# Order of the output stores and residual loads in the SP queue's steady-state schedule

A Trainium2 kernel in raw Bass, reviewed for correctness before it was run.

## The reference

~~~python
import numpy as np
import jax
import jax.numpy as jnp
def _softmax(x, axis=-1):
    return jax.nn.softmax(x, axis=axis)
def _gelu(x):
    return jax.nn.gelu(x, approximate=True)
def _silu(x):
    return jax.nn.silu(x)
def _sigmoid(x):
    return jax.nn.sigmoid(x)
def _layernorm(x, axis=-1, eps=1e-05):
    m = jnp.mean(x, axis=axis, keepdims=True)
    v = jnp.var(x, axis=axis, keepdims=True)
    return (x - m) / jnp.sqrt(v + eps)
def _scatter_add(tgt, idx, src, axis=0):
    return tgt.at[idx].add(src)
def _segment_sum(src, seg, n):
    return jax.ops.segment_sum(src, seg, n)
kernel_name = 'mk_xattn_seq_d1_seqx_r2_e184a8'
def setup_inputs(seed: int=0):
    np.random.seed(seed)
    _w = jnp.asarray
    def _rec_inputs():
        import jax
        import jax.numpy as jnp
        _rk = jax.random.key(seed)
        x = -0.0001108 + 0.9999 * jax.random.normal(jax.random.fold_in(_rk, 1), (2, 2048, 640), jnp.float32)
        _lenS = 2048 - jax.random.randint(jax.random.fold_in(_rk, 7), (2,), 0, max(1, 2048 // 4) + 1, jnp.int32)
        _lenS2 = 154 - jax.random.randint(jax.random.fold_in(_rk, 8), (2,), 0, max(1, 154 // 4) + 1, jnp.int32)
        _ctx_2048P = jax.random.normal(jax.random.fold_in(_rk, 11), (2, 16, 1024), jnp.float32)
        _ctx_2048c = jax.random.dirichlet(jax.random.fold_in(_rk, 511), 0.3 * jnp.ones((16,), jnp.float32), (2, 154))
        _ctx_2048t = jnp.einsum('bsk,bkd->bsd', _ctx_2048c, _ctx_2048P)
        _ctx_2048t = _ctx_2048t * jax.lax.rsqrt(jnp.mean(jnp.square(_ctx_2048t)) + 1e-12) * 0.953939
        ctx_2048 = -0.000395056 + 1.00006 * (_ctx_2048t + 0.3 * jax.random.normal(jax.random.fold_in(_rk, 611), (2, 154, 1024), jnp.float32))
        return (x, ctx_2048)
    x, ctx_2048 = _rec_inputs()
    def _L0_xattn_setup():
        import jax, jax.numpy as jnp
        import numpy as np
        NUM_HEADS = 20
        TEXT_LEN = 77
        IP_SCALE = 1.0
        def _attend(q, k, v, sm_scale):
            scores = jnp.einsum('bhsd,bhld->bhsl', q, k) * sm_scale
            probs = jax.nn.softmax(scores, axis=-1)
            return jnp.einsum('bhsl,bhld->bhsd', probs, v)
        def _split_heads(x, h):
            b, s, c = x.shape
            return x.reshape(b, s, h, c // h).transpose(0, 2, 1, 3)
        def _merge_heads(x):
            b, h, s, d = x.shape
            return x.transpose(0, 2, 1, 3).reshape(b, s, h * d)
        key = jax.random.key(seed)
        ks = jax.random.split(key, 8)
        B, S, C, CC, L = (8, 2048, 640, 1024, TEXT_LEN + 4)
        sd_q = 1.0 / np.sqrt(C)
        sd_kv = 1.0 / np.sqrt(CC)
        return {'hidden_states': jax.random.normal(ks[0], (B, S, C), jnp.float32), 'encoder_hidden_states': jax.random.normal(ks[1], (B, L, CC), jnp.float32), 'Wq': jax.random.normal(ks[2], (C, C), jnp.float32) * sd_q, 'Wk': jax.random.normal(ks[3], (C, CC), jnp.float32) * sd_kv, 'Wv': jax.random.normal(ks[4], (C, CC), jnp.float32) * sd_kv, 'Wk_ip': jax.random.normal(ks[5], (C, CC), jnp.float32) * sd_kv, 'Wv_ip': jax.random.normal(ks[6], (C, CC), jnp.float32) * sd_kv, 'Wo': jax.random.normal(ks[7], (C, C), jnp.float32) * sd_q, 'bo': jnp.zeros((C,), jnp.float32)}
    _L0_xattn_all = _L0_xattn_setup()
    _L0_xattn_in = {k: v for k, v in _L0_xattn_all.items() if k in ('Wq', 'Wk', 'Wv', 'Wk_ip', 'Wv_ip', 'Wo', 'bo')}
    del _L0_xattn_all
    return {'x': x, 'ctx_2048': ctx_2048, 'L0_xattn_Wq': _L0_xattn_in['Wq'], 'L0_xattn_Wk': _L0_xattn_in['Wk'], 'L0_xattn_Wv': _L0_xattn_in['Wv'], 'L0_xattn_Wk_ip': _L0_xattn_in['Wk_ip'], 'L0_xattn_Wv_ip': _L0_xattn_in['Wv_ip'], 'L0_xattn_Wo': _L0_xattn_in['Wo'], 'L0_xattn_bo': _L0_xattn_in['bo']}
def reference(x, ctx_2048, L0_xattn_Wq, L0_xattn_Wk, L0_xattn_Wv, L0_xattn_Wk_ip, L0_xattn_Wv_ip, L0_xattn_Wo, L0_xattn_bo):
    import jax
    import jax.numpy as jnp
    def _L0_xattn_ref(hidden_states, encoder_hidden_states, Wq, Wk, Wv, Wk_ip, Wv_ip, Wo, bo):
        import jax, jax.numpy as jnp
        import numpy as np
        NUM_HEADS = 20
        TEXT_LEN = 77
        IP_SCALE = 1.0
        def _attend(q, k, v, sm_scale):
            scores = jnp.einsum('bhsd,bhld->bhsl', q, k) * sm_scale
            probs = jax.nn.softmax(scores, axis=-1)
            return jnp.einsum('bhsl,bhld->bhsd', probs, v)
        def _split_heads(x, h):
            b, s, c = x.shape
            return x.reshape(b, s, h, c // h).transpose(0, 2, 1, 3)
        def _merge_heads(x):
            b, h, s, d = x.shape
            return x.transpose(0, 2, 1, 3).reshape(b, s, h * d)
        residual = hidden_states
        B, S, C = hidden_states.shape
        H = NUM_HEADS
        D = C // H
        sm_scale = 1.0 / jnp.sqrt(jnp.asarray(D, hidden_states.dtype))
        text = encoder_hidden_states[:, :TEXT_LEN, :]
        ip = encoder_hidden_states[:, TEXT_LEN:, :]
        q = _split_heads(hidden_states @ Wq.T, H)
        k = _split_heads(text @ Wk.T, H)
        v = _split_heads(text @ Wv.T, H)
        out_text = _merge_heads(_attend(q, k, v, sm_scale))
        k_ip = _split_heads(ip @ Wk_ip.T, H)
        v_ip = _split_heads(ip @ Wv_ip.T, H)
        out_ip = _merge_heads(_attend(q, k_ip, v_ip, sm_scale))
        out = out_text + IP_SCALE * out_ip
        out = out @ Wo.T + bo
        return out + residual
    x = _L0_xattn_ref(x, ctx_2048, L0_xattn_Wq, L0_xattn_Wk, L0_xattn_Wv, L0_xattn_Wk_ip, L0_xattn_Wv_ip, L0_xattn_Wo, L0_xattn_bo)
    return x
_drawn_inputs = setup_inputs
def setup_inputs(seed=0):
    import zlib
    import numpy as np
    out = dict(_drawn_inputs(seed))
    spreads = {'L0_xattn_bo': (0.0, 0.1)}
    factors = {}
    for name, (base, spread) in spreads.items():
        noise = np.random.default_rng([zlib.crc32(name.encode()), seed]).standard_normal(out[name].shape)
        drawn = base * np.exp(spread * noise) if base else spread * noise
        out[name] = jnp.asarray(drawn.astype(out[name].dtype))
    for name, factor in factors.items():
        out[name] = (out[name] * factor).astype(out[name].dtype)
    return out
~~~

## The kernel before

This version passed the check below.

Parts that the change does not touch are left out, as marked.

~~~python
from contextlib import ExitStack
import numpy as np
import concourse.bass as bass
from concourse import mybir
ACT = mybir.ActivationFunctionType
ALU = mybir.AluOpType
AXIS = mybir.AxisListType
F32 = mybir.dt.float32
F32R = mybir.dt.float32r
P = 128
BATCHES, SEQ, C, CTX_C = 2, 2048, 640, 1024
HEADS, KEYS, BRANCHES = 20, 77, 2
D = C // HEADS
SCALE = float(np.float32(1.0) / np.sqrt(np.float32(D)))
GROUP = P // D
GROUPS = C // P
CTX_CHUNKS = CTX_C // P
N = 256
SUB = N // P
TILES = BATCHES * SEQ // N
STEPS = TILES // BATCHES
UNITS = TILES * GROUPS
BLK = BRANCHES * KEYS
SHIFT_ROW = 3 * D
STACK = SHIFT_ROW + BRANCHES
PASSES = 3
STEPS_OF_PRODUCT = PASSES * GROUPS
MAX_ITEMS = GROUP + 1
SPREAD_LAG = 5
OUT_LAG = 10
STORE_LAG = 11
HALF = D // 2
WARM_UP = 7
PIECES = [(0, 1), (1, 2), (2, 4), (4, 6), (6, 8)]
DMA = 16
class Unit:
    def __init__(self, t, c):
        carry, c = divmod(c, GROUPS * BATCHES)
        self.t, self.c = t + carry, c
        self.batch, self.g = divmod(c, GROUPS)
        self.slot = c % 2
        self.fixed = isinstance(self.t, int)
    def plus(self, k):
        return Unit(self.t, self.c + k)
    def tile_plus(self, k):
        return Unit(self.t, self.c - self.g + k * GROUPS)
    def number(self, scale=1, plus=0):
        return self.t * (GROUPS * BATCHES * scale) + (self.c * scale + plus)
    def tile(self, scale=1, plus=0):
        return self.t * (BATCHES * scale) + (self.batch * scale + plus)
    def uses_of_slot(self, scale=1):
        return self.t * (GROUPS * BATCHES // 2 * scale) + (self.c // 2 + 1) * scale
    def exists(self):
        return not self.fixed or 0 <= self.t < STEPS
def wait(eng, sem, value):
    if not isinstance(value, int) or value > 0:
        eng.wait_ge(sem, value)
def build(nc, x_d, ctx_d, wq_d, wk_d, wv_d, wo_d, bo_d, out_d):
    with ExitStack() as stack:
        def sbuf(name, shape, dt=F32, scope=stack):
            return scope.enter_context(nc.sbuf_tensor(name, shape, dt))
        def psum(name):
            return stack.enter_context(nc.psum_tensor(name, [P, 512], F32))
        def sem(name):
            return stack.enter_context(nc.semaphore(name))
        wq_hi = sbuf("wq_hi", [P, GROUPS, C], F32R)
        wo_hi = sbuf("wo_hi", [P, GROUPS, C], F32R)
        with ExitStack() as raw:
            wq_raw = sbuf("wq_raw", [P, GROUPS, C], scope=raw)
            wo_raw = sbuf("wo_raw", [P, GROUPS, C], scope=raw)
        wq_lo = sbuf("wq_lo", [P, GROUPS, C], F32R)
        wo_lo = sbuf("wo_lo", [P, GROUPS, C], F32R)
        k_stack = sbuf("k_stack", [P, BRANCHES, HEADS, BATCHES, KEYS], F32R)
        k_heads = sbuf("k_heads", [P, GROUPS, BATCHES, BRANCHES, KEYS], F32R)
        v = sbuf("v", [P, BRANCHES, BATCHES, C])
        bo = sbuf("bo", [P, GROUPS])
        ident = sbuf("ident", [P, P])
        sum_first = sbuf("sum_first", [P, D])
        sum_one = sbuf("sum_one", [P, 2 * D])
        low_rows = sbuf("low_rows", [P, 1])
        spread = sbuf("spread", [P, GROUPS, GROUP, D], F32R)
        x_raw = sbuf("x_raw", [P, GROUPS, N])
        x_hi = sbuf("x_hi", [P, BATCHES, GROUPS, N], F32R)
        x_lo = sbuf("x_lo", [P, BATCHES, GROUPS, N], F32R)
        q_hi = sbuf("q_hi", [P, 2, N], F32R)
        q_stack = sbuf("q_stack", [P, 2, GROUP, N], F32R)
        row_max = sbuf("row_max", [P, 2, BRANCHES, GROUP, SUB])
        max_rows = sbuf("max_rows", [BRANCHES * SUB * GROUP, 2, P], F32R)
        with ExitStack() as before:
            stage = [sbuf(f"stage{i}", [P, CTX_CHUNKS * C], scope=before) for i in range(BRANCHES)]
            ctx = sbuf("ctx", [P, BRANCHES, CTX_CHUNKS, BATCHES, KEYS], scope=before)
        probs = sbuf("probs", [P, GROUP, BRANCHES * N])
        scaled = sbuf("scaled", [P, 2, BRANCHES * N])
        attn_hi = sbuf("attn_hi", [P, BATCHES, GROUPS, N], F32R)
        pv_sb = sbuf("pv_sb", [P, GROUPS, BRANCHES * N])
        attn_lo = sbuf("attn_lo", [P, BATCHES, GROUPS, N], F32R)
        res = sbuf("res", [P, GROUPS, N])
        inv = sbuf("inv", [P, BRANCHES * N])
        inv_parts = sbuf("inv_parts", [P, BRANCHES * N], F32R)
        y = sbuf("y", [P, 2, N])
        v_chan = [stage[0][:, (GROUP + 2) * BRANCHES * N + br * GROUPS * BATCHES * KEYS:][:, 0:GROUPS * BATCHES * KEYS]
                  .rearrange("p (g n) -> p g n", g=GROUPS) for br in range(BRANCHES)]
        q_ps = psum("q_ps")
        x_ps = psum("x_ps")
        a_ps = [psum("a_ps0"), psum("a_ps1")]
        b_ps = [psum("b_ps0"), psum("b_ps1")]
        pv_ps = psum("pv_ps")
        sum_ps = psum("sum_ps")
        x_loaded = sem("x_loaded")
        wq_loaded, wo_loaded = sem("wq_loaded"), sem("wo_loaded")
        bo_loaded = sem("bo_loaded")
        ctx_loaded = [[sem(f"ctx_loaded{br}_{n}") for n in range(len(PIECES))] for br in range(BRANCHES)]
        wk_loaded = [[sem(f"wk_loaded{br}_{n}") for n in range(len(PIECES))] for br in range(BRANCHES)]
        wv_loaded = [[sem(f"wv_loaded{br}_{n}") for n in range(len(PIECES))] for br in range(BRANCHES)]
        wq_hi_done, wq_lo_done = sem("wq_hi_done"), sem("wq_lo_done")
        wo_hi_done, wo_lo_done = sem("wo_hi_done"), sem("wo_lo_done")
        consts = sem("consts")
        low_rows_done = sem("low_rows_done")
        shift_done = sem("shift_done")
        rows_picked = sem("rows_picked")
        k_acc = sem("k_acc")
        k_hi_done = sem("k_hi_done")
        k_lo_done = sem("k_lo_done")
        k_copied = [sem(f"k_copied{n}") for n in range(2)]
        v_acc = sem("v_acc")
        v_kept = [sem(f"v_kept{n}") for n in range(2)]
        v_turned = sem("v_turned")
        v_done = [sem(f"v_done{n}") for n in range(2)]
        v_zeroed = sem("v_zeroed")
        probs_zeroed = sem("probs_zeroed")
        x_hi_done, x_lo_done = sem("x_hi_done"), sem("x_lo_done")
        q_acc = sem("q_acc")
        q_hi_done = sem("q_hi_done")
        q_top_done = sem("q_top_done")
        q_low_done = sem("q_low_done")
        q_third = [sem(f"q_third{s}") for s in range(2)]
        max_ready, max_turned_over = sem("max_ready"), sem("max_turned_over")
        first_max_ready = sem("first_max_ready")
        max_read = sem("max_read")
        max_in = [sem(f"max_in{s}") for s in range(2)]
        b_ready, b_drained = sem("b_ready"), sem("b_drained")
        pv_ready = sem("pv_ready")
        pv_drained = sem("pv_drained")
        inv_done = sem("inv_done")
        sums_ready = sem("sums_ready")
        inv_spread = sem("inv_spread")
        out_ready = sem("out_ready")
        scaled_done = sem("scaled_done")
        y_done = sem("y_done")
        y_added = sem("y_added")
        last_added = sem("last_added")
        attn_done = sem("attn_done")
        attn_hi_done, attn_lo_done = sem("attn_hi_done"), sem("attn_lo_done")
        res_loaded = [sem(f"res_loaded{m}") for m in range(GROUPS)]
        stored = sem("stored")
        INV_STEPS = BRANCHES + 2
        K_ITEMS = BRANCHES * GROUPS
        max_banks = [*b_ps, *a_ps]
        k_banks = [a_ps, b_ps]
        v_banks = [[pv_ps, sum_ps], b_ps]
        turn_banks = [x_ps, pv_ps, sum_ps]
        def group_cols(g):
            return slice(g // 2 * BATCHES * KEYS, (g // 2 + 1) * BATCHES * KEYS)
        LAST = Unit(STEPS - 1, GROUPS)
        last_out = [x_ps, pv_ps, x_ps, pv_ps, x_ps, *a_ps, *b_ps, q_ps]
        LAST_CHUNKS = [LAST.plus(m) for m in range(-GROUPS, GROUPS)]
        def last_place(c):
            return x_raw[:, c.g, :] if c.number() >= LAST.number() else res[:, c.g, :]
        block = stack.enter_context(nc.Block())
        def stages(emit, peeled=1):
            def pair(t):
                for c in range(GROUPS * BATCHES):
                    emit(Unit(t, c))
            for t in range(peeled):
                pair(t)
            with emit.engine.Fori(peeled, STEPS - 1) as t:
                pair(t)
            pair(STEPS - 1)
        @block.sync
        def _(sp):
            def pieces(weights, br, loaded, parts=range(len(PIECES)), with_ctx=False):
                w = stage[br][:].rearrange("p (k c) -> p k c", k=CTX_CHUNKS)
                for n in parts:
                    first, end = PIECES[n]
                    if with_ctx:
                        sp.dma_start(ctx[:, br, first:end], ctx_d[:, br, first:end]).then_inc(ctx_loaded[br][n], DMA)
                    sp.dma_start(w[:, first:end], weights[br, :, first:end]).then_inc(loaded[br][n], DMA)
            pieces(wk_d, 0, wk_loaded, with_ctx=True)
            pieces(wk_d, 1, wk_loaded, with_ctx=True)
            sp.wait_ge(k_acc, 1)
            pieces(wv_d, 0, wv_loaded, range(3))
            sp.dma_start(wq_raw[:], wq_d).then_inc(wq_loaded, DMA)
            pieces(wv_d, 0, wv_loaded, range(3, 4))
            sp.dma_start(x_raw[:], x_d[0, 0]).then_inc(x_loaded, DMA)
            pieces(wv_d, 0, wv_loaded, range(4, len(PIECES)))
            sp.dma_start(bo[:], bo_d).then_inc(bo_loaded, DMA)
            sp.wait_ge(k_acc, 2)
            pieces(wv_d, 1, wv_loaded)
            sp.dma_start(wo_raw[:], wo_d).then_inc(wo_loaded, DMA)
            sp.wait_ge(x_lo_done, 1)
            sp.dma_start(x_raw[:], x_d[0, 1]).then_inc(x_loaded, DMA)
            def maxima(u):
                wait(sp, max_read, u.number(MAX_ITEMS, MAX_ITEMS))
                sp.dma_start(q_stack[SHIFT_ROW:STACK, u.slot].bitcast(F32),
                             max_rows[:, u.slot, :].bitcast(F32)).then_inc(max_in[u.slot], DMA)
            def store(c):
                wait(sp, y_added, c.number(1, 1))
                sp.dma_start(out_d[c.t, c.batch, :, c.g, :], res[:, c.g, :]).then_inc(stored, DMA)
            def load_residual(c):
                wait(sp, stored, c.number(DMA, (1 - GROUPS) * DMA))
                if c.fixed and c.number() == 0:
                    sp.wait_ge(v_acc, BRANCHES)
                sp.dma_start(res[:, c.g, :], x_d[c.t, c.batch, :, c.g, :]).then_inc(res_loaded[c.g], DMA)
            def third_block(u):
                wait(sp, q_top_done, u.number(1, 1))
                sp.dma_start(q_stack[2 * D:3 * D, u.slot].bitcast(F32),
                             q_stack[0:D, u.slot].bitcast(F32)).then_inc(q_third[u.slot], DMA)
            def emit(u):
                ahead = u.tile_plus(2)
                if u.plus(1).exists():
                    maxima(u.plus(1))
                if u.plus(GROUPS - STORE_LAG - 1).exists():
                    load_residual(u.plus(GROUPS - STORE_LAG - 1))
                if u.plus(-STORE_LAG).exists():
                    store(u.plus(-STORE_LAG))
                if u.g == 2 and ahead.exists():
                    wait(sp, x_lo_done, u.tile(1, 2))
                    sp.dma_start(x_raw[:], x_d[ahead.t, ahead.batch]).then_inc(x_loaded, DMA)
                if u.plus(2).exists():
                    third_block(u.plus(2))
            third_block(Unit(0, 0))
            maxima(Unit(0, 0))
            third_block(Unit(0, 1))
            emit.engine = sp
            stages(emit, 2)
            load_residual(LAST.plus(-2))
            store(LAST.plus(GROUPS - STORE_LAG))
            load_residual(LAST.plus(-1))
            for n, c in enumerate(LAST_CHUNKS):
                sp.wait_ge(last_added, n + 1)
                sp.dma_start(out_d[c.t, c.batch, :, c.g, :], last_place(c)).then_inc(stored, DMA)
            sp.wait_ge(stored, TILES * GROUPS * DMA)
        @block.gpsimd
        def _(pool):
            nc.gpsimd.memset(ident[:], 0.0).then_inc(consts, 1)
            pool.wait_ge(consts, 1)
            nc.gpsimd.affine_select(out=ident[:], in_=ident[:], compare_op=ALU.not_equal, fill=1.0, base=0,
                                    pattern=[[-1, P]], channel_multiplier=1).then_inc(consts, 1)
            nc.gpsimd.memset(sum_one[:], 0.0).then_inc(consts, 1)
            nc.gpsimd.memset(sum_first[:], 1.0).then_inc(consts, 1)
            pool.wait_ge(consts, 4)
            nc.gpsimd.memset(sum_one[:, D - 1:2 * D:HALF], 1.0).then_inc(consts, 1)
            for c in (0, HALF):
                nc.gpsimd.memset(sum_first[:, c + 1:c + GROUPS], 0.0).then_inc(consts, 1)
            nc.gpsimd.memset(spread[:].bitcast(F32), 0.0).then_inc(consts, 1)
            for step, row in enumerate((0, HALF)):
                pool.wait_ge(consts, 8 + step)
                nc.gpsimd.affine_select(out=spread[:], in_=spread[:], compare_op=ALU.not_equal, fill=1.0, base=-row,
                                        pattern=[[-1, GROUPS], [-D, GROUP], [0, D]],
                                        channel_multiplier=1).then_inc(consts, 1)
            def split_x(u):
                wait(pool, x_hi_done, u.tile(1, 1))
                nc.gpsimd.tensor_tensor(x_lo[:, u.batch], x_raw[:], x_hi[:, u.batch].bitcast(F32),
                                        ALU.subtract).then_inc(x_lo_done, 1)
            def add_branches(u):
                wait(pool, scaled_done, u.number(1, 1))
                s = u.slot
                nc.gpsimd.tensor_tensor(scaled[:, s, 0:N], scaled[:, s, 0:N], scaled[:, s, N:2 * N],
                                        ALU.add).then_inc(attn_done, 1)
            def attn_low(u):
                wait(pool, attn_hi_done, u.number(1, 1))
                nc.gpsimd.tensor_tensor(attn_lo[:, u.batch, u.g, :], scaled[:, u.slot, 0:N],
                                        attn_hi[:, u.batch, u.g, :].bitcast(F32), ALU.subtract).then_inc(attn_lo_done, 1)
            def add_residual(c):
                wait(pool, y_done, c.number(1, 1))
                wait(pool, res_loaded[c.g], c.tile(DMA, DMA))
                nc.gpsimd.tensor_tensor(res[:, c.g, :], y[:, c.slot, :], res[:, c.g, :], ALU.add).then_inc(y_added, 1)
            def emit(u):
                ahead, norm, chunk = u.tile_plus(1), u.plus(-SPREAD_LAG), u.plus(-OUT_LAG)
                if norm.plus(-1).exists():
                    if u.g == 1:
                        add_branches(norm.plus(-1))
                    attn_low(norm.plus(-1))
                if norm.exists() and u.g != 0:
                    add_branches(norm)
                if u.g == 1 and ahead.exists() and not (u.fixed and u.number() == 1):
                    split_x(ahead)
                if chunk.exists():
                    add_residual(chunk)
            split_x(Unit(0, 0))
            split_x(Unit(0, GROUPS))
            emit.engine = pool
            stages(emit)
            attn_low(LAST.plus(-1))
            add_branches(LAST)
            for g in range(GROUPS):
                if g + 1 < GROUPS:
                    add_branches(LAST.plus(g + 1))
                attn_low(LAST.plus(g))
        @block.scalar
        def _(act):
            def q_high(u):
                wait(act, q_acc, u.number(1, 1))
                wait(act, max_ready, u.number(1, -1))
                wait(act, q_low_done, u.number(1, -1))
                nc.scalar.activation(q_hi[:, u.slot, :], q_ps[:, 0:N], ACT.Copy).then_inc(q_hi_done, 1)
            def q_top(u):
                wait(act, b_ready, u.number(GROUP, -GROUP))
                wait(act, q_hi_done, u.number(1, 1))
                for j in range(GROUP):
                    done = nc.scalar.activation(q_stack[0:D, u.slot, j, :],
                                                q_hi[j * D:(j + 1) * D, u.slot, :].bitcast(F32), ACT.Copy)
                done.then_inc(q_top_done, 1)
            def exp(u, j):
                wait(act, b_ready, u.number(GROUP, j + 1))
                if j == 0:
                    wait(act, pv_ready, u.number())
                nc.scalar.activation(probs[0:KEYS, j, :], b_ps[j % 2][0:KEYS, :], ACT.Exp).then_inc(b_drained, 1)
            def keep_pv(u):
                wait(act, pv_ready, u.number(1, 1))
                wait(act, scaled_done, u.number(1, 1 - SPREAD_LAG))
                nc.scalar.activation(pv_sb[:, u.g, :], pv_ps[:], ACT.Copy).then_inc(pv_drained, 1)
            def split_x(u):
                wait(act, x_loaded, u.tile(DMA, DMA))
                wait(act, q_acc, u.number(1, -GROUPS))
                nc.scalar.activation(x_hi[:, u.batch], x_raw[:], ACT.Copy).then_inc(x_hi_done, 1)
            def add_bias(c):
                wait(act, out_ready, c.number(1, 1))
                nc.scalar.activation(y[:, c.slot, :], x_ps[:, 0:N], ACT.Identity, bias=bo[:, c.g:c.g + 1]).then_inc(y_done, 1)
            def attn_high(u):
                wait(act, attn_done, u.number(1, 1))
                nc.scalar.activation(attn_hi[:, u.batch, u.g, :], scaled[:, u.slot, 0:N], ACT.Copy).then_inc(attn_hi_done, 1)
            def emit(u):
                ahead, nxt = u.tile_plus(2), u.plus(2)
                norm, chunk = u.plus(-1 - SPREAD_LAG), u.plus(-OUT_LAG)
                exp(u, 0)
                exp(u, 1)
                if u.plus(-1).exists():
                    keep_pv(u.plus(-1))
                exp(u, 2)
                if norm.exists() and u.g != 1:
                    attn_high(norm)
                exp(u, 3)
                if nxt.exists():
                    q_high(nxt)
                    q_top(nxt)
                if norm.exists() and u.g == 1:
                    attn_high(norm)
                if chunk.exists():
                    add_bias(chunk)
                if u.g == GROUPS - 1 and ahead.exists():
                    split_x(ahead)
                if u.fixed and u.number() == 0:
                    split_x(Unit(0, GROUPS))
                if u.fixed and u.number() in range(GROUPS):
                    weight_high(wo_hi[:, u.g], wo_raw[:, u.g], wo_loaded, wo_hi_done)
            def weight_high(hi, raw, loaded, done):
                act.wait_ge(loaded, DMA)
                nc.scalar.activation(hi, raw, ACT.Copy).then_inc(done, 1)
            def keys_high(item):
                br, g = divmod(item, GROUPS)
                act.wait_ge(k_acc, br + 1)
                if g >= 2:
                    act.wait_ge(k_lo_done, item - 1)
                nc.scalar.activation(k_heads[:, g, :, br, :],
                                     k_banks[br][g % 2][:, group_cols(g)].rearrange("p (b n) -> p b n", b=BATCHES),
                                     ACT.Copy, scale=SCALE).then_inc(k_hi_done, 1)
            def keys_top(item):
                br, g = divmod(item, GROUPS)
                act.wait_ge(k_hi_done, item + 1)
                for j in range(GROUP):
                    nc.scalar.activation(k_stack[0:D, br, g * GROUP + j],
                                         k_heads[j * D:(j + 1) * D, g, :, br, :].bitcast(F32),
                                         ACT.Copy).then_inc(k_copied[0], 1)
            def keep_v(br):
                act.wait_ge(v_acc, br + 1)
                nc.scalar.activation(v_chan[br][:, 0::2],
                                     v_banks[br][0][:, 0:3 * BATCHES * KEYS].rearrange("p (g n) -> p g n", g=3),
                                     ACT.Copy).then_inc(v_kept[0], 1)
            def place_v(item):
                br, g = divmod(item, GROUPS)
                act.wait_ge(v_turned, item + 1)
                nc.scalar.activation(v[0:KEYS, br, :, g * P:(g + 1) * P],
                                     turn_banks[item % 3][0:KEYS, 0:BATCHES * P].rearrange("p (b c) -> p b c", b=BATCHES),
                                     ACT.Copy).then_inc(v_done[0], 1)
            act.wait_ge(consts, 2)
            act.wait_ge(shift_done, 1)
            for br in range(BRANCHES):
                nc.scalar.activation(k_stack[SHIFT_ROW:STACK, br], k_stack[SHIFT_ROW:STACK, br].bitcast(F32), ACT.Copy,
                                     scale=ident[SHIFT_ROW:STACK, SHIFT_ROW + br:SHIFT_ROW + br + 1]).then_inc(rows_picked, 1)
            text_items, ip_items = range(GROUPS), range(GROUPS, K_ITEMS)
            for item in text_items:
                keys_high(item)
            for item in text_items:
                keys_top(item)
            for item in ip_items:
                keys_high(item)
            weight_high(wq_hi[:], wq_raw[:], wq_loaded, wq_hi_done)
            split_x(Unit(0, 0))
            for item in ip_items:
                keys_top(item)
            keep_v(0)
            q_high(Unit(0, 0))
            q_top(Unit(0, 0))
            act.wait_ge(v_zeroed, 1)
            for item in range(0, GROUPS, 2):
                place_v(item)
            keep_v(1)
            q_high(Unit(0, 1))
            for item in range(GROUPS + 1, K_ITEMS, 2):
                place_v(item)
            q_top(Unit(0, 1))
            act.wait_ge(probs_zeroed, 1)
            act.wait_ge(bo_loaded, DMA)
            emit.engine = act
            stages(emit)
            keep_pv(LAST.plus(GROUPS - 1))
            for g in range(-1, GROUPS):
                attn_high(LAST.plus(g))
        @block.vector
        def _(dve):
            nc.vector.memset(k_stack[SHIFT_ROW:STACK].bitcast(F32), -1.0).then_inc(shift_done, 1)
            nc.vector.memset(v[64:P], 0.0).then_inc(v_zeroed, 1)
            dve.wait_ge(consts, 2)
            nc.vector.tensor_reduce(low_rows[:], ident[:].rearrange("p (j d) -> p j d", j=GROUP)[:, :, HALF:], AXIS.XY,
# ... lines 426 to 448 left out
            def invert_branch(u, br):
                wait(dve, sums_ready, u.tile(1, 1))
                half = slice(br * N, (br + 1) * N)
                nc.vector.reciprocal(inv[:, half], sum_ps[:, half]).then_inc(inv_done, 1)
            def split_inverse(u):
                wait(dve, inv_spread, u.number())
                wait(dve, inv_done, u.tile(INV_STEPS, BRANCHES))
                nc.vector.tensor_copy(inv_parts[:], inv[:]).then_inc(inv_done, 1)
                wait(dve, inv_done, u.tile(INV_STEPS, BRANCHES + 1))
# ... lines 458 to 465 left out
            def finish_last(n):
                c = LAST_CHUNKS[n]
                dve.wait_ge(out_ready, c.number(1, 1))
                if c.number() < LAST.number():
                    dve.wait_ge(res_loaded[c.g], c.tile(DMA, DMA))
# ... lines 471 to 568 left out
        def _(pe):
            LAST_CHUNK = PASSES * (GROUPS - 1)
# ... lines 571 to 574 left out
            def project_q(u, first=0, end=STEPS_OF_PRODUCT):
# ... lines 576 to 578 left out
                if first == 0:
                    if u.g == 0:
                        wait(pe, x_lo_done, u.tile(1, 1))
# ... lines 582 to 623 left out
            def row_sums(u):
                if not u.plus(2).exists():
                    wait(pe, b_drained, u.number(GROUP, GROUP))
                if u.g == 0:
                    wait(pe, inv_done, u.tile(INV_STEPS, BRANCHES - INV_STEPS))
# ... lines 629 to 650 left out
            def spread_inverse(u):
                if u.g == 0:
                    wait(pe, inv_done, u.tile(INV_STEPS, INV_STEPS))
# ... lines 654 to 675 left out
            def end_last_tiles():
                def spread_last(g):
                    if g == 0:
                        pe.wait_ge(inv_done, LAST.tile(INV_STEPS, INV_STEPS))
# ... lines 680 to 807 left out
def kernel(x, ctx_2048, L0_xattn_Wq, L0_xattn_Wk, L0_xattn_Wv, L0_xattn_Wk_ip, L0_xattn_Wv_ip, L0_xattn_Wo, L0_xattn_bo):
# ... lines 809 to 825 left out
    args = [nc.dram_tensor(name, a.shape, mybir.dt.from_np(a.dtype), kind="ExternalInput").ap()
            for name, a in arrays.items()]
    out = nc.dram_tensor("y_out", (STEPS, BATCHES, P, GROUPS, N), F32, kind="ExternalOutput").ap()
# ... lines 829 to 832 left out
~~~

## The change

In each unit of the SP instruction stream, the finished chunk is now sent to DRAM before the residual of a later chunk is requested. The output of chunk `u-11` then leaves as soon as `y_added` allows. It no longer sits behind `load_residual`, whose own wait is on an earlier store. The load for chunk `u-7` follows, still guarded by its wait on `stored`, and its data is not needed until several units later.

~~~diff
--- before.py
+++ after.py
@@ -218,12 +218,12 @@
             def emit(u):
                 ahead = u.tile_plus(2)
                 if u.plus(1).exists():
                     maxima(u.plus(1))
+                if u.plus(-STORE_LAG).exists():
+                    store(u.plus(-STORE_LAG))
                 if u.plus(GROUPS - STORE_LAG - 1).exists():
                     load_residual(u.plus(GROUPS - STORE_LAG - 1))
-                if u.plus(-STORE_LAG).exists():
-                    store(u.plus(-STORE_LAG))
                 if u.g == 2 and ahead.exists():
                     wait(sp, x_lo_done, u.tile(1, 2))
                     sp.dma_start(x_raw[:], x_d[ahead.t, ahead.batch]).then_inc(x_loaded, DMA)
                 if u.plus(2).exists():
~~~

## The check

The check is the build for the chip, then a run in the instruction-level simulator with its race detector on. The run must end, and the outputs must be finite and agree with the reference within bounds. The ways it can end:

A. it passes
B. a data race: two accesses to the same memory (SBUF, PSUM or DRAM) that nothing orders, a PSUM bank conflict among them
C. a semaphore race: a wait that different increments can meet, or an increment or clear that is not ordered with a wait and can change what the wait sees
D. deadlock or hang: instructions wait on each other for ever, whether the build finds the cycle, the simulator stops, or the run times out
E. NaN or inf turns up in an output or on the way
F. wrong values: finite, but they differ from the reference by more than the check allows
G. a read of memory that was never written or still holds another tile's data, or an access out of bounds
H. the build refuses the kernel: no space, an operand or instruction that the hardware rules do not allow, or a check of the builder such as low-precision accumulation
I. the chip stops the program with an error

## The review, before the run

The change swaps two calls in the SP `emit`. The buffer concerned is `res`, with five slots indexed by `c.g`, and the semaphore is `stored`, shared by every output store.

**Who touches `res`.** `load_residual(c)` writes `res[:, c.g, :]` by DMA. Pool's `add_residual(c)` updates it in place, and `store(c)` reads it by DMA. The load for `c` overwrites the slot of chunk `c-5`, so it must come after `store(c-5)` has finished reading. The only wait for that is `wait(sp, stored, c.number(DMA, (1 - GROUPS) * DMA))`, which is `stored >= 16*(c-4)`.

**Counts.** In `emit(u)` the load is for `c = u-7`, so the wait is `stored >= 16*(u-11)`. Nominally that covers stores 0 to `u-12`, and `u-12` is the chunk whose slot is reused.

- Old order: exactly stores 0 to `u-12` had been issued at the wait. The total that could arrive was `16*(u-11)`, so only full completion of all of them could meet it.
- New order: `store(u-11)` is issued first, so up to `16*(u-10)` can arrive. The wait can now be met partly by increments of the newer store.

First case: at `u=11`, `store(0)` is issued and `load_residual(4)` has threshold 0, so it does not wait. At `u=12`, `store(1)` is issued, then `load_residual(5)` waits for `stored >= 16` with 32 increments outstanding or arrived. Chunk 5 reuses slot 0, which `store(0)` reads. Either store, or a mix of their per-engine increments, can supply the 16.

**Does anything else order the two stores?** `store(1)` waits for `y_added >= 2`, which follows Pool's add of chunk 1. That depends on `y_done` and `res_loaded[1]`, and neither depends on completion of `store(0)`. In steady state the previous unit's load waited only for `16*(u-12)`, nominally stores up to `u-13`. Thus `u-12` and `u-11` may be in flight together.

Sharing the SP queue does not close the gap. The Trainium skill's DMA page says that completion is not FIFO per issuing engine. It also says that two in-flight DMAs sharing one semaphore let a threshold pass before the earlier one has landed. The rest of the kernel respects this, with one semaphore per piece (`wk_loaded`), per slot (`max_in`, `q_third`) and per group (`res_loaded`).

Simulated timing may well let store `u-12` finish first, so finite values could come out right. A detector that works by ordering should still object to the ambiguous wait. An overwrite of `res` under a store would be a data race, but the ambiguous semaphore is the more direct report.

**Checked and found safe.**
- Deadlock: `store(u-11)` needs Pool's add from its unit `u-1` and a residual requested at SP's `emit(u-4)`. The delayed load `u-7` is first needed at Pool's unit `u+3`. `maxima(u+1)` still comes first and `third_block(u+2)` still follows both calls.
- Tail: after `emit(79)`, `load_residual(73)` waits for 69 stores with 69 issued. Then `store(69)` is issued and `load_residual(74)` waits for 70 of 70. Both waits are exact.
- Final stores: ten chunks bring the total to 80 stores, and the last wait is `TILES * GROUPS * DMA` = 1280, the full total.
- `x_raw`: its reload is still guarded by `x_lo_done` and is not moved.
- First residual: `load_residual(0)` keeps its `v_acc` wait.
- Shapes, dtypes, PSUM banks, numerics and allocation are unchanged.

**Least trust:** the `stored` wait in `load_residual`, now reached with one store more issued than it counts.

Chances: A 8%, B 9%, C 79%, D 1%, E 0.5%, F 1%, G 0.5%, H 0.5%, I 0.5%.

Forecast: C.

## The result

The version failed with a semaphore race.

~~~text
SemaphoreRace: SP (I-161) waits for semaphore $189 stored >= 16, which can be met by SP (I-152) (incremented it to 16) and also by SP (I-159) (incremented it to 32): on hardware the wait may pass after either.
~~~

## The repair

A later version passed the same check. Against the failing version:

~~~diff
--- before.py
+++ after.py
@@ -197,38 +197,39 @@
             sp.wait_ge(k_acc, 2)
             pieces(wv_d, 1, wv_loaded)
             sp.dma_start(wo_raw[:], wo_d).then_inc(wo_loaded, DMA)
             sp.wait_ge(x_lo_done, 1)
             sp.dma_start(x_raw[:], x_d[0, 1]).then_inc(x_loaded, DMA)
             def maxima(u):
                 wait(sp, max_read, u.number(MAX_ITEMS, MAX_ITEMS))
                 sp.dma_start(q_stack[SHIFT_ROW:STACK, u.slot].bitcast(F32),
                              max_rows[:, u.slot, :].bitcast(F32)).then_inc(max_in[u.slot], DMA)
+            out_tiles = out_d.rearrange("s b p g n -> (s b) p g n")
             def store(c):
                 wait(sp, y_added, c.number(1, 1))
-                sp.dma_start(out_d[c.t, c.batch, :, c.g, :], res[:, c.g, :]).then_inc(stored, DMA)
+                sp.dma_start(out_tiles[c.tile(), :, c.g, :], res[:, c.g, :]).then_inc(stored, DMA)
             def load_residual(c):
                 wait(sp, stored, c.number(DMA, (1 - GROUPS) * DMA))
                 if c.fixed and c.number() == 0:
                     sp.wait_ge(v_acc, BRANCHES)
                 sp.dma_start(res[:, c.g, :], x_d[c.t, c.batch, :, c.g, :]).then_inc(res_loaded[c.g], DMA)
             def third_block(u):
                 wait(sp, q_top_done, u.number(1, 1))
                 sp.dma_start(q_stack[2 * D:3 * D, u.slot].bitcast(F32),
                              q_stack[0:D, u.slot].bitcast(F32)).then_inc(q_third[u.slot], DMA)
             def emit(u):
                 ahead = u.tile_plus(2)
                 if u.plus(1).exists():
                     maxima(u.plus(1))
+                if u.plus(GROUPS - STORE_LAG - 1).exists():
+                    load_residual(u.plus(GROUPS - STORE_LAG - 1))
                 if u.plus(-STORE_LAG).exists():
                     store(u.plus(-STORE_LAG))
-                if u.plus(GROUPS - STORE_LAG - 1).exists():
-                    load_residual(u.plus(GROUPS - STORE_LAG - 1))
                 if u.g == 2 and ahead.exists():
                     wait(sp, x_lo_done, u.tile(1, 2))
                     sp.dma_start(x_raw[:], x_d[ahead.t, ahead.batch]).then_inc(x_loaded, DMA)
                 if u.plus(2).exists():
                     third_block(u.plus(2))
             third_block(Unit(0, 0))
             maxima(Unit(0, 0))
             third_block(Unit(0, 1))
             emit.engine = sp
~~~

## Which parts matter

Each of these was run through the same check:

- only the part of the repair at lines 206 to 208 (from `def store(c):`) of the failing version: failed with a semaphore race, as before
- only the part of the repair at lines 222 to 225 (from `if u.plus(-STORE_LAG).exists():`) of the failing version: passed the check

## Why

**The fault.** It lies in the order of two calls in the SP `emit`. The failing version runs `store(u.plus(-STORE_LAG))` and then `load_residual(u.plus(GROUPS - STORE_LAG - 1))`. All output stores add 16 to one semaphore, `stored`. `load_residual(c)` relies on that total through `wait(sp, stored, c.number(DMA, (1 - GROUPS) * DMA))`, which is `stored >= 16*(c-4)`.

With `GROUPS = 5` and `STORE_LAG = 11`, `emit(u)` stores chunk `u-11` and loads the residual of chunk `u-7`. The load's threshold is `16*(u-11)`, the full total of stores 0 to `u-12`. Store `u-12` is the one that reads the `res` slot about to be overwritten, since chunks `u-12` and `u-7` share a slot.

In the passing order, only those stores have been issued when the wait is reached. The count can then arrive in one way only: every one of them has finished. In the failing order, store `u-11` is already in flight. Up to `16*(u-10)` can arrive, so the wait no longer says which store ended.

**How the message comes about.**
- At `u = 11`, `store(0)` is issued and the load of chunk 4 has threshold 0, which the helper `wait` skips.
- At `u = 12`, `store(1)` is issued and the load of chunk 5 waits for `16*(5-4) = 16`. This is the first wait on `stored` with a positive threshold.

The first increment takes `stored` to 16 and the second to 32. By those values I-152 is `store(0)`, I-159 is `store(1)` and I-161 is the instruction held by the wait of `load_residual(5)`. The tool reports this pair: `stored >= 16` can be met by the increment to 16 and also by the one to 32. Nothing before the wait orders the completion of the two stores. `store(1)` waits only on `y_added`, which does not depend on `store(0)` having finished.

**The repair.** The lines that matter put the load before the store again in `emit`. Run alone, that part passed. It restores the invariant that no more stores have been issued than the wait counts. This is a cure: the load cannot be issued until the store reading its slot has completed, and the next store is issued only after that wait. It does mean that each store issued in `emit` after the first again stands behind the wait for the one before it.

The `out_tiles` rearrangement has nothing to do with the fault. `c.tile()` is `t*2 + batch`, so `out_tiles[c.tile(), :, c.g, :]` names the same bytes as `out_d[c.t, c.batch, :, c.g, :]`. Run alone, that part failed with the same kind of race.

**Not settled.** The evidence does not show whether the failing version would have produced wrong values, because the tool reported the race first. A semaphore per `res` slot, so that each load waits only for the store of its own slot, might allow the new order. That is not run. No timing is shown for either order.

## On a chip

The early pass of the wait is possible on the chip: the Trainium skill's DMA page says that completions are not FIFO per issuing engine, and that two DMAs in flight on one semaphore can meet a threshold before the earlier one has landed. Whether `res` would then be overwritten under the store is not shown. The same page says that an earlier descriptor in one engine's queue has finished reading when a later one completes, which could shield the store if both DMAs put a partition on the same engine.

## The review in hindsight

The review was right, in both the letter and the place. The deciding step was counting what had been issued at the wait, not only the threshold: "The total that could arrive was `16*(u-11)`" in the old order, against "up to `16*(u-10)` can arrive" in the new.

It then gave the first concrete case, `u=12` with `store(1)` issued before `load_residual(5)` waits for 16. That matches the tool's values of 16 and 32.

It also asked whether anything else ordered the two stores, and closed that by following `store(1)` back through `y_added`, `y_done` and `res_loaded[1]`. Finally, it separated the ambiguous wait from the possible overwrite of `res`, which is why it chose C over B. No real flaw shows in these steps.

## What to carry to other kernels

When a change moves a DMA ahead of a wait on the semaphore that the DMA itself increments, recount the increments that can be outstanding at the wait. If more are issued than the threshold counts, and nothing orders their completions, the wait no longer identifies which transfer ended. Issuing both DMAs from one engine does not supply that order. In this kernel, putting the wait back before the newer issue passed the check, because the wait then counts every store issued so far.
